# A change to a kernel

A Trainium2 kernel in Tile. Each change is traced through the code before it is run; then its result is given, and at the end why.

## The inputs

The reference program's inputs, by name, type and shape:

~~~text
x: float32 [4, 96, 64, 64]
L0_conv_ln_g: float32 [2, 96]
L0_conv_ln_b: float32 [2, 96]
L0_conv_in_w: float32 [2, 96, 384]
L0_conv_conv_w: float32 [2, 192, 4]
L0_conv_conv_b: float32 [2, 192]
L0_conv_xproj_w: float32 [2, 192, 38]
L0_conv_dt_w: float32 [2, 6, 192]
L0_conv_dt_b: float32 [2, 192]
L0_conv_A_log: float32 [2, 192, 16]
L0_conv_Dp: float32 [2, 192]
L0_conv_out_w: float32 [2, 192, 96]
L0_conv_gp_w: float32 [96, 96]
L0_conv_gp_b: float32 [96]
L0_conv_fus_w: float32 [96, 192]
L0_conv_fus_b: float32 [96]
L0_conv_bn_g: float32 [96]
L0_conv_bn_b: float32 [96]
L1_conv_in_w_a: float32 [192, 96]
L1_conv_conv_w_a: float32 [96, 1, 3, 3]
L1_conv_conv_b_a: float32 [96]
L1_conv_xproj_w_a: float32 [4, 22, 96]
L1_conv_dt_w_a: float32 [4, 96, 6]
L1_conv_dt_b_a: float32 [4, 96]
L1_conv_A_logs_a: float32 [384, 8]
L1_conv_Ds_a: float32 [384]
L1_conv_ln_g_a: float32 [96]
L1_conv_ln_b_a: float32 [96]
L1_conv_out_w_a: float32 [96, 96]
L1_conv_in_w_b: float32 [192, 96]
L1_conv_conv_w_b: float32 [96, 1, 3, 3]
L1_conv_conv_b_b: float32 [96]
L1_conv_xproj_w_b: float32 [4, 22, 96]
L1_conv_dt_w_b: float32 [4, 96, 6]
L1_conv_dt_b_b: float32 [4, 96]
L1_conv_A_logs_b: float32 [384, 8]
L1_conv_Ds_b: float32 [384]
L1_conv_ln_g_b: float32 [96]
L1_conv_ln_b_b: float32 [96]
L1_conv_out_w_b: float32 [96, 96]
L2_attn_w1: float32 [192, 96]
L2_attn_bn1_gamma: float32 [192]
L2_attn_bn1_beta: float32 [192]
L2_attn_bn1_mean: float32 [192]
L2_attn_bn1_var: float32 [192]
L2_attn_r: float32 [192, 192]
L2_attn_i: float32 [192, 192]
L2_attn_rb: float32 [192]
L2_attn_ib: float32 [192]
L2_attn_w2: float32 [96, 192]
L2_attn_bn2_gamma: float32 [96]
L2_attn_bn2_beta: float32 [96]
L2_attn_bn2_mean: float32 [96]
L2_attn_bn2_var: float32 [96]
L2_ffn_W1: float32 [384, 96]
L2_ffn_b1: float32 [384]
L2_ffn_W2: float32 [96, 384]
L2_ffn_b2: float32 [96]
L3_attn_Wqkv: float32 [96, 288]
L3_attn_bqkv: float32 [288]
L3_attn_Wff: float32 [96, 96]
L3_attn_bff: float32 [96]
L3_ffn_W1: float32 [384, 96]
L3_ffn_b1: float32 [384]
L3_ffn_W2: float32 [96, 384]
L3_ffn_b2: float32 [96]
~~~

## The kernel

This version passes the check below.

~~~python
from contextlib import ExitStack
import numpy as np
import concourse.bass as bass
import concourse.tile as tile
from concourse import mybir
from concourse._compat import with_exitstack
F32 = mybir.dt.float32
F16 = mybir.dt.float16
F8 = mybir.dt.float8e5
AF = mybir.ActivationFunctionType
ALU = mybir.AluOpType
PSUM = bass.MemoryType.PSUM
DRAM = bass.MemoryType.DRAM
NB, C, HW, L = 4, 96, 64, 4096
T, W = 1024, 512
NT, NW = L // T, L // W
DIN, NS0, RK = 192, 16, 6
NS1, NDIR = 8, 4
HID = 192
NF = 64
NHEAD, HD = 6, 16
FF = 384
EPS = 1e-5
def shape_constants():
    f = np.float32
    out = {}
    out["c_ident"] = np.eye(128, dtype=f)
    out["c_mean"] = np.full((C, 1), 1.0 / C, f)
    out["c_center"] = np.eye(C, dtype=f) - np.full((C, C), 1.0 / C, f)
    g = np.arange(C) // 3
    out["c_group"] = ((g[:, None] == g[None, :]) / 3.0).astype(f)
    hd = np.arange(C) // HD
    out["c_heads"] = ((hd[:, None] == hd[None, :]) * HD**-0.5).astype(f)
    p = np.arange(128)
    for name, n, ch in (("0", NS0, p % 8), ("1", NS1, p // NS1)):
        dl = 128 // n
        sel = np.zeros((C, C // dl, 128), f)
        for j in range(C // dl):
            sel[j * dl + ch, j, p] = 1.0
        out["c_sel" + name] = sel
        out["c_red" + name] = np.ascontiguousarray(sel.transpose(2, 1, 0))
    a = np.arange(NF, dtype=np.float64)
    th = 2 * np.pi * np.outer(a, a) / NF
    fwd = np.concatenate([np.cos(th), -np.sin(th)], 1) / NF
    out["c_fwd"] = np.concatenate([fwd, fwd], 0).astype(f)
    inv = np.block([[np.cos(th), -np.sin(th)], [-np.sin(th), -np.cos(th)]]) / NF
    out["c_inv"] = inv.astype(f)
    ph = 2 * np.pi * ((a[:, None, None] * (a[None, :, None] + NF * a[None, None, :])) % (NF * NF)) / (NF * NF)
    co, si = np.cos(ph), np.sin(ph)
    out["c_twid"] = np.concatenate(
        [np.concatenate([co, -si], 2), np.concatenate([si, co], 2)], 0
    ).astype(f)
    return out
V96 = {}
_n = 0
for _name, _k in (
    ("ln_g", 2), ("ln_b", 2), ("conv_b", 4), ("dt_b", 4), ("Dp", 4),
    ("gp_b", 1), ("fus_b", 1), ("bn_g", 1), ("bn_b", 1),
    ("s_conv_b", 2), ("s_dt_b", 8), ("s_Ds", 8), ("s_ln_g", 2), ("s_ln_b", 2),
    ("g1", 2), ("be1", 2), ("m1", 2), ("v1", 2), ("rd", 2), ("id", 2), ("rb", 2), ("ib", 2),
    ("g2", 1), ("be2", 1), ("m2", 1), ("v2", 1), ("fb2a", 1), ("fb2b", 1), ("bff", 1),
):
    V96[_name] = (_n, _k)
    _n += _k
NV96 = _n
def arrange(w):
    o = {}
    def cols(a):
        return np.asarray(a).reshape(-1, C).T
    def halves(a):
        return np.asarray(a).reshape(-1, 2, C).transpose(2, 0, 1).reshape(C, -1)
    v = {}
    p = "L0_conv_"
    v["ln_g"], v["ln_b"] = cols(w[p + "ln_g"]), cols(w[p + "ln_b"])
    v["conv_b"], v["dt_b"], v["Dp"] = halves(w[p + "conv_b"]), halves(w[p + "dt_b"]), halves(w[p + "Dp"])
    for n in ("gp_b", "fus_b", "bn_g", "bn_b"):
        v[n] = cols(w[p + n])
    q = "L1_conv_"
    s = ("_a", "_b")
    def both(n, f):
        return np.concatenate([f(w[q + n + x]) for x in s], 1)
    v["s_conv_b"] = both("conv_b", cols)
    v["s_dt_b"], v["s_Ds"] = both("dt_b", cols), both("Ds", cols)
    v["s_ln_g"], v["s_ln_b"] = both("ln_g", cols), both("ln_b", cols)
    r = "L2_attn_"
    for n, src in (("g1", "bn1_gamma"), ("be1", "bn1_beta"), ("m1", "bn1_mean"), ("v1", "bn1_var"),
                   ("rb", "rb"), ("ib", "ib")):
        v[n] = halves(w[r + src])
    v["rd"], v["id"] = halves(np.diagonal(w[r + "r"])), halves(np.diagonal(w[r + "i"]))
    for n, src in (("g2", "bn2_gamma"), ("be2", "bn2_beta"), ("m2", "bn2_mean"), ("v2", "bn2_var")):
        v[n] = cols(w[r + src])
    v["fb2a"], v["fb2b"] = cols(w["L2_ffn_b2"]), cols(w["L3_ffn_b2"])
    v["bff"] = cols(w["L3_attn_bff"])
    o["w_v96"] = np.concatenate([v[n] for n in V96], 1)
    o["w_in0"] = w[p + "in_w"].transpose(1, 0, 2)
    o["w_conv0"] = np.broadcast_to(w[p + "conv_w"].transpose(0, 2, 1)[None], (C + 1, 2, 4, DIN))
    o["w_bc0"] = w[p + "xproj_w"][:, :, RK:].reshape(2, 2, C, 2 * NS0).transpose(2, 0, 1, 3)
    o["w_xdt0"] = w[p + "xproj_w"][:, :, :RK].transpose(2, 0, 1)
    o["w_dt0"] = w[p + "dt_w"].transpose(1, 0, 2)
    o["w_alog0"] = w[p + "A_log"].reshape(2, DIN // 8, 8, NS0).transpose(3, 2, 0, 1).reshape(128, 2, DIN // 8)
    o["w_out0"] = w[p + "out_w"].reshape(2, 2, C, C).transpose(2, 0, 1, 3)
    o["w_gp"] = w[p + "gp_w"].T
    o["w_fus"] = w[p + "fus_w"].reshape(C, 2, C).transpose(2, 1, 0)
    o["w_in1"] = np.stack([w[q + "in_w" + x].T for x in s], 1)
    xq = np.stack([w[q + "xproj_w" + x] for x in s], 0)
    o["w_conv1"] = np.broadcast_to(
        np.stack([w[q + "conv_w" + x].reshape(C, 9).T for x in s], 0)[None], (C, 2, 9, C)
    )
    o["w_bc1"] = xq[:, :, RK:].transpose(3, 0, 1, 2)
    o["w_xdt1"] = xq[:, :, :RK].transpose(2, 0, 1, 3)
    o["w_dt1"] = np.stack([w[q + "dt_w" + x] for x in s], 0).transpose(3, 0, 1, 2)
    o["w_alog1"] = np.stack(
        [w[q + "A_logs" + x].reshape(NDIR, C * NS1 // 128, 128) for x in s], 0
    ).transpose(3, 0, 1, 2)
    o["w_out1"] = np.stack([w[q + "out_w" + x].T for x in s], 1)
    o["w_w1"] = w[r + "w1"].reshape(2, C, C).transpose(1, 0, 2)
    o["w_w2"] = w[r + "w2"].T.reshape(2, C, C).transpose(1, 0, 2)
    o["w_f1"] = np.stack([w[k + "W1"].T for k in ("L2_ffn_", "L3_ffn_")], 1)
    o["w_f2"] = np.stack([w[k + "W2"].T.reshape(3, 128, C) for k in ("L2_ffn_", "L3_ffn_")], 0).transpose(2, 0, 1, 3)
    o["w_fb1"] = np.stack([w[k + "b1"].reshape(3, 128) for k in ("L2_ffn_", "L3_ffn_")], 0).transpose(2, 0, 1)
    wq = np.concatenate([w["L3_attn_Wqkv"], w["L3_attn_bqkv"][None]], 0)
    o["w_q"] = wq[:, :C].T
    o["w_kv"] = wq[:, C:]
    o["w_ff"] = w["L3_attn_Wff"]
    return {n: np.ascontiguousarray(a) for n, a in o.items()}
class Common:
    def __init__(self, ctx, tc, w):
        nc = self.nc = tc.nc
        self.tc = tc
        self.w = w
        cp = self.cp = ctx.enter_context(tc.tile_pool(name="common", bufs=1))
        nc.scalar.preload_act_table_set("exp_and_others")
        self.v96 = self.load(cp, "w_v96")
        self.mean_w = self.load(cp, "c_mean")
        self.center_w = self.load(cp, "c_center")
        self.ident = self.load(cp, "c_ident")
        self.mhalf = cp.tile([128, T // 128], F32, name="mhalf")
        nc.vector.memset(self.mhalf, -0.5)
    def load(self, pool, name):
        src = self.w[name]
        t = pool.tile(list(src.shape), F32, name=name)
        self.nc.sync.dma_start(out=t, in_=src)
        return t
    def vec(self, name, i=0):
        at, n = V96[name]
        return self.v96[:, at + i:at + i + 1]
    def vecs(self, name):
        at, n = V96[name]
        return self.v96[:, at:at + n]
    def rsqrt(self, pool, src, eps, name):
        nc = self.nc
        p, n = src.shape
        ve = pool.tile([p, n], F32, tag=name + "_e", name=name + "_e")
        nc.vector.tensor_scalar(ve, src, eps, None, ALU.add)
        rs = pool.tile([p, n], F32, tag=name, name=name)
        nc.gpsimd.tensor_tensor(rs, ve, self.mhalf[:p, 0:n], ALU.pow)
        return rs
    def layer_norm(self, wk, ps, x, out):
        nc = self.nc
        width = x.shape[1]
        d = wk.tile([C, width], F32, tag="ln_d", name="ln_d", bufs=1)
        sq = wk.tile([C, width], F32, tag="ln_sq", name="ln_sq", bufs=1)
        n = width // 128
        vps = ps.tile([128, n], F32, tag="mm", name="ln_var")
        for at in range(0, width, W):
            cs = slice(at, at + W)
            mps = ps.tile([C, W], F32, tag="mm", name="ln_cent")
            nc.tensor.matmul(mps, self.center_w, x[:, cs], start=True, stop=True)
            nc.scalar.activation(sq[:, cs], mps, AF.Square)
            nc.scalar.copy(d[:, cs], mps)
            for j in range(at // 128, (at + W) // 128):
                nc.tensor.matmul(
                    vps[:, j:j + 1], sq[:, j * 128:(j + 1) * 128], self.mean_w, start=True, stop=True
                )
        rs = self.rsqrt(wk, vps, EPS, "ln_rs")
        for at in range(0, width, W):
            cs = slice(at, at + W)
            rps = ps.tile([C, W], F32, tag="mm", name="ln_rstd")
            for j in range(W // 128):
                q = at // 128 + j
                nc.tensor.matmul(
                    rps[:, j * 128:(j + 1) * 128], rs[:, q:q + 1].to_broadcast([128, C]), self.ident,
                    start=True, stop=True,
                )
            if out.dtype == F8:
                nc.vector.tensor_tensor(out[:, cs], d[:, cs], rps, ALU.mult, saturate=False)
            else:
                nc.vector.tensor_tensor(out[:, cs], d[:, cs], rps, ALU.mult)
class Scan:
    def __init__(self, k, wk, rep, ps, n_state, red, sel=None):
        self.k, self.nc = k, k.nc
        self.wk, self.rep, self.ps, self.red, self.sel = wk, rep, ps, red, sel
        self.ns, self.dl = n_state, 128 // n_state
        self.count = 0
    def spread_states(self, src):
        if self.ns == NS0:
            return bass.AP(src.tensor, src.offset, [(T, self.ns), (0, self.dl), (1, T)])
        return bass.AP(src.tensor, src.offset, [(0, self.dl), (T, self.ns), (1, T)])
    def spread_channels(self, src, j):
        at = src.offset + j * self.dl * T
        if self.ns == NS0:
            return bass.AP(src.tensor, at, [(0, self.ns), (T, self.dl), (1, T)])
        return bass.AP(src.tensor, at, [(T, self.dl), (0, self.ns), (1, T)])
    def states(self, dram):
        bc = self.wk.tile([128, 2, T], F32, tag="bc", name="bc")
        for m in range(2):
            self.nc.sync.dma_start(out=bc[:, m, :], in_=self.spread_states(dram[m * self.ns:(m + 1) * self.ns, :]))
        return bc
    def chunk(self, j, acol, delta, du_dram, delta_dram, bc, init, keep, yps, first, last, rev):
        nc = self.nc
        da = self.rep.tile([128, T], F32, tag="sc_a", name="sc_a")
        for at in range(0, T, W):
            cs = slice(at, at + W)
            dps = self.ps.tile([128, W], F32, tag="rep", name="rep_d", bufs=3)
            nc.tensor.matmul(dps, self.sel[:, j, :], delta[:, cs], start=True, stop=True)
            nc.scalar.activation(da[:, cs], dps, AF.Exp, scale=acol)
        h = self.rep.tile([128, T], F32, tag="sc_h", name="sc_h")
        nc.sync.dma_start(out=h, in_=self.spread_channels(du_dram, j))
        on = nc.gpsimd if self.count % 3 == 0 else nc.vector
        self.count += 1
        on.tensor_tensor(h, h, bc[:, 0, :], ALU.mult)
        if rev:
            nc.vector.tensor_tensor_scan(h[:, ::-1], da[:, ::-1], h[:, ::-1], init, ALU.mult, ALU.add)
        else:
            nc.vector.tensor_tensor_scan(h, da, h, init, ALU.mult, ALU.add)
        if keep is not None:
            nc.scalar.copy(keep, h[:, 0:1] if rev else h[:, T - 1:T])
        nc.gpsimd.tensor_tensor(h, h, bc[:, 1, :], ALU.mult)
        for at in range(0, T, W):
            cs = slice(at, at + W)
            nc.tensor.matmul(yps[:, cs], self.red[:, j, :], h[:, cs], start=first, stop=last)
@with_exitstack
def stage_mamba(ctx: ExitStack, k: Common, x: bass.AP, mid: bass.AP, bn: bass.AP):
    nc, tc = k.nc, k.tc
    wp = ctx.enter_context(tc.tile_pool(name="m_w", bufs=1))
    wk = ctx.enter_context(tc.tile_pool(name="m_wk", bufs=2))
    rep = ctx.enter_context(tc.tile_pool(name="m_rep", bufs=4))
    dr = ctx.enter_context(tc.tile_pool(name="m_dr", bufs=3, space=DRAM))
    ps = ctx.enter_context(tc.tile_pool(name="m_ps", bufs=3, space=PSUM))
    NCH = C // 8
    bc_w = k.load(wp, "w_bc0")
    xdt = k.load(wp, "w_xdt0")
    dt_w = k.load(wp, "w_dt0")
    acol = k.load(wp, "w_alog0")
    out_w = k.load(wp, "w_out0")
    gp_w = k.load(wp, "w_gp")
    fus_w = k.load(wp, "w_fus")
    red = k.load(wp, "c_red0")
    sc = Scan(k, wk, rep, ps, NS0, red, k.load(wp, "c_sel0"))
    nc.scalar.activation(acol, acol, AF.Exp)
    nc.vector.tensor_scalar(acol, acol, -1.0, None, ALU.mult)
    wdt = wp.tile([C, 2, 2, DIN], F32, name="wdt0")
    conv_w = wp.tile([C + 1, 2, 4, DIN], F32, name="conv_w0")
    z_w = wp.tile([C + 1, 2, DIN], F32, name="z_w0")
    dp_w = wp.tile([C, 2, 2, C], F32, name="dp_w0")
    with tc.tile_pool(name="m_ld", bufs=1) as ld:
        in_w = k.load(ld, "w_in0")
        taps = k.load(ld, "w_conv0")
        gl = ld.tile([C, C + 1], F32, name="gl")
        for i in range(2):
            for q in range(2):
                pw = ps.tile([C, DIN], F32, tag="mm", name="wdt_ps")
                nc.tensor.matmul(pw, xdt[:, i, q * C:(q + 1) * C], dt_w[:, i, :], start=True, stop=True)
                nc.vector.tensor_copy(wdt[:, i, q, :], pw)
                nc.vector.tensor_scalar(dp_w[:, i, q, :], k.ident[:C, :C], k.vec("Dp", i * 2 + q), None, ALU.mult)
            nc.vector.tensor_scalar(gl[:, 0:C], k.ident[:C, :C], k.vec("ln_g", i), None, ALU.mult)
            nc.vector.tensor_copy(gl[:, C:C + 1], k.vec("ln_b", i))
            pw = ps.tile([C + 1, 2 * DIN], F32, tag="mm", name="in_ps")
            nc.tensor.matmul(pw, gl, in_w[:, i, :], start=True, stop=True)
            for tap in range(4):
                nc.vector.tensor_tensor(conv_w[:, i, tap, :], pw[:, 0:DIN], taps[:, i, tap, :], ALU.mult)
            nc.vector.tensor_copy(z_w[:, i, :], pw[:, DIN:2 * DIN])
    stats = wp.tile([C, NB * L // W, 6], F32, name="bn_stats")
    hns = []
    for i in range(2):
        hn = wp.tile([C + 1, T + 3], F32, name="hn%d" % i)
        nc.vector.memset(hn[C:C + 1, :], 1.0)
        hns.append(hn)
    def before(i, t, s, hn, hn_prev):
        if t == 0:
            nc.vector.memset(hn[:, 0:3], 0.0)
        else:
            nc.vector.tensor_copy(hn[:, 0:3], hn_prev[:, T:T + 3])
        k.layer_norm(wk, ps, s, hn[0:C, 3:3 + T])
        xc = wk.tile([C, 2, T], F32, tag="xc", name="xc")
        sz = wk.tile([C, 2, T], F32, tag="sz", name="sz")
        delta = wk.tile([C, 2, T], F32, tag="delta", name="delta")
        bcs = wk.tile([2 * NS0, T], F32, tag="bcs", name="bcs")
        for q in range(2):
            for at in range(0, T, W):
                pz = ps.tile([C, W], F32, tag="mm", name="xc_ps")
                for tap in range(4):
                    nc.tensor.matmul(
                        pz, conv_w[:, i, tap, q * C:(q + 1) * C], hn[:, at + tap:at + tap + W],
                        start=tap == 0, stop=tap == 3,
                    )
                nc.scalar.activation(xc[:, q, at:at + W], pz, AF.Silu, bias=k.vec("conv_b", i * 2 + q))
        for q in range(2):
            for at in range(0, T, W):
                pz = ps.tile([C, W], F32, tag="mm", name="z_ps")
                nc.tensor.matmul(
                    pz, z_w[:, i, q * C:(q + 1) * C], hn[:, 3 + at:3 + at + W], start=True, stop=True
                )
                nc.scalar.activation(sz[:, q, at:at + W], pz, AF.Silu)
        for at in range(0, T, W):
            pb = ps.tile([2 * NS0, W], F32, tag="mm", name="bc_ps")
            for kk in range(2):
                nc.tensor.matmul(pb, bc_w[:, i, kk, :], xc[:, kk, at:at + W], start=kk == 0, stop=kk == 1)
            nc.scalar.copy(bcs[:, at:at + W], pb)
        bcd = dr.tile([2 * NS0, T], F32, tag="bcd", name="bcd")
        nc.sync.dma_start(out=bcd, in_=bcs)
        dds = []
        for q in range(2):
            for at in range(0, T, W):
                pd = ps.tile([C, W], F32, tag="mm", name="dt_ps")
                for kk in range(2):
                    nc.tensor.matmul(
                        pd, wdt[:, i, kk, q * C:(q + 1) * C], xc[:, kk, at:at + W], start=kk == 0, stop=kk == 1
                    )
                nc.scalar.activation(delta[:, q, at:at + W], pd, AF.Softplus, bias=k.vec("dt_b", i * 2 + q))
            du = wk.tile([C, T], F32, tag="du", name="du")
            nc.gpsimd.tensor_tensor(du, delta[:, q, :], xc[:, q, :], ALU.mult)
            dd = None
            ud = dr.tile([C, T], F32, tag="ud%d" % q, name="ud")
            nc.sync.dma_start(out=ud, in_=du)
            dds.append((dd, ud))
        return xc, sz, delta, dds, sc.states(bcd)
    def scans(i, t, ready, carry_prev, carry):
        xc, sz, delta, dds, bc = ready
        ys = []
        for q in range(2):
            yps = ps.tile([C, T], F32, tag="y", name="y_ps", bufs=1)
            for at in range(0, T, W):
                nc.tensor.matmul(yps[:, at:at + W], dp_w[:, i, q, :], xc[:, q, at:at + W], start=True, stop=False)
            for j in range(NCH):
                c = q * NCH + j
                sc.chunk(
                    j, acol[:, i, c:c + 1], delta[:, q, :], dds[q][1], dds[q][0], bc,
                    0.0 if t == 0 else carry_prev[:, c:c + 1],
                    None if t == NT - 1 else carry[:, c:c + 1], yps, False, j == NCH - 1, False,
                )
            y = wk.tile([C, T], F32, tag="yg%d" % q, name="yg", bufs=1)
            nc.vector.tensor_tensor(y, yps, sz[:, q, :], ALU.mult)
            ys.append(y)
        return ys
    def after(b, i, t, s, ys, gterm):
        for at in range(0, T, W):
            cs = slice(at, at + W)
            po = ps.tile([C, W], F32, tag="mm", name="out_ps")
            for q in range(2):
                nc.tensor.matmul(po, out_w[:, i, q, :], ys[q][:, cs], start=q == 0, stop=q == 1)
            nc.vector.tensor_tensor(s[:, cs], s[:, cs], po, ALU.add)
        if i == 1:
            for at in range(0, T, W):
                cs = slice(at, at + W)
                pf = ps.tile([C, W], F32, tag="mm", name="fus_ps")
                nc.tensor.matmul(pf, fus_w[:, 0, :], s[:, cs], start=True, stop=True)
                o = wk.tile([C, W], F32, tag="fused", name="fused")
                nc.scalar.activation(o, pf, AF.Identity, bias=gterm)
                nc.vector.bn_stats(stats[:, (b * L + t * T + at) // W, :], o)
                nc.sync.dma_start(out=mid[b, :, t * T + at:t * T + at + W], in_=o)
    def load_part(b, t):
        s = wk.tile([C, T], F32, tag="seq", name="seq", bufs=6)
        nc.sync.dma_start(out=s, in_=x[b, :, t * T:(t + 1) * T])
        if t == 0:
            images[b] = [[], wk.tile([C, L // W, 6], F32, tag="gp_st", name="gp_st"), None]
        parts, st, _ = images[b]
        parts.append(s)
        for r in range(T // W):
            nc.vector.bn_stats(st[:, t * (T // W) + r, :], s[:, r * W:(r + 1) * W])
        if t < NT - 1:
            return
        mv = wk.tile([C, 2], F32, tag="gp_mv", name="gp_mv")
        nc.vector.bn_aggr(mv, st.rearrange("p a b -> p (a b)"))
        gps = ps.tile([C, 1], F32, tag="mm", name="gp_ps")
        nc.tensor.matmul(gps, gp_w, mv[:, 0:1], start=True, stop=True)
        gp = wk.tile([C, 1], F32, tag="gp", name="gp")
        nc.scalar.activation(gp, gps, AF.Relu, bias=k.vec("gp_b"))
        gps2 = ps.tile([C, 1], F32, tag="mm", name="gp_ps2")
        nc.tensor.matmul(gps2, fus_w[:, 1, :], gp, start=True, stop=True)
        gterm = wk.tile([C, 1], F32, tag="gterm", name="gterm")
        nc.vector.tensor_tensor(gterm, gps2, k.vec("fus_b"), ALU.add)
        images[b][2] = gterm
    turns = [(b, i, t) for b in range(NB) for i in range(2) for t in range(NT)]
    images = {}
    def prepare(n):
        b, i, t = turns[n]
        if i == 0:
            load_part(b, t)
        return before(i, t, images[b][0][t], hns[n % 2], hns[(n + 1) % 2])
    ready = prepare(0)
    carry_prev = None
    for n, (b, i, t) in enumerate(turns):
        soon = prepare(n + 1) if n + 1 < len(turns) else None
        carry = wk.tile([128, 2 * NCH], F32, tag="carry", name="carry")
        ys = scans(i, t, ready, carry_prev, carry)
        after(b, i, t, images[b][0][t], ys, images[b][2])
        ready, carry_prev = soon, carry
    mv = wp.tile([C, 2], F32, name="bn_mv")
    nc.vector.bn_aggr(mv, stats.rearrange("p a b -> p (a b)"))
    rs = k.rsqrt(wp, mv[:, 1:2], EPS, "bn_rs")
    nc.vector.tensor_tensor(bn[:, 0:1], rs, k.vec("bn_g"), ALU.mult)
    sm = wp.tile([C, 1], F32, name="bn_sm")
    nc.vector.tensor_tensor(sm, mv[:, 0:1], bn[:, 0:1], ALU.mult)
    nc.vector.tensor_tensor(bn[:, 1:2], k.vec("bn_b"), sm, ALU.subtract)
@with_exitstack
def stage_ss2d(ctx: ExitStack, k: Common, x: bass.AP, mid: bass.AP, bn: bass.AP, mid2: bass.AP):
    nc, tc = k.nc, k.tc
    wp = ctx.enter_context(tc.tile_pool(name="s_w", bufs=1))
    big = ctx.enter_context(tc.tile_pool(name="s_big", bufs=1))
    wk = ctx.enter_context(tc.tile_pool(name="s_wk", bufs=2))
    rep = ctx.enter_context(tc.tile_pool(name="s_rep", bufs=4))
    dr = ctx.enter_context(tc.tile_pool(name="s_dr", bufs=3, space=DRAM))
    ps = ctx.enter_context(tc.tile_pool(name="s_ps", bufs=3, space=PSUM))
    NCH = C // 16
    PW = HW + 2
    in_w = k.load(wp, "w_in1")
    conv_w = k.load(wp, "w_conv1")
    bc_w = k.load(wp, "w_bc1")
    xdt = k.load(wp, "w_xdt1")
    dt_w = k.load(wp, "w_dt1")
    acol = k.load(wp, "w_alog1")
    out_w = k.load(wp, "w_out1")
    group = k.load(wp, "c_group")
    red = k.load(wp, "c_red1")
    sc = Scan(k, wk, rep, ps, NS1, red, k.load(wp, "c_sel1"))
    nc.scalar.activation(acol, acol, AF.Exp)
    nc.vector.tensor_scalar(acol, acol, -1.0, None, ALU.mult)
    wdt = wp.tile([C, 2, NDIR, C], F32, name="wdt1")
    dsum = wp.tile([C, 2], F32, name="dsum")
    for i in range(2):
        for tap in range(9):
            nc.vector.tensor_tensor(conv_w[:, i, tap, :], conv_w[:, i, tap, :], in_w[:, i, 0:C], ALU.mult)
        for d in range(NDIR):
            pw = ps.tile([C, C], F32, tag="mm", name="wdt_ps")
            nc.tensor.matmul(pw, xdt[:, i, d, :], dt_w[:, i, d, :], start=True, stop=True)
            nc.vector.tensor_copy(wdt[:, i, d, :], pw)
        nc.vector.tensor_reduce(dsum[:, i:i + 1], k.vecs("s_Ds")[:, i * 4:i * 4 + 4], mybir.AxisListType.X, ALU.add)
    xp = wp.tile([C, PW, PW], F32, name="xp")
    nc.gpsimd.memset(xp, 0.0)
    def rows(r, n):
        return xp[:, 1 + r:1 + r + n, 1:1 + HW]
    def before(i, d, t, src):
        delta = wk.tile([C, T], F32, tag="delta", name="delta")
        bcs = wk.tile([2 * NS1, T], F32, tag="bcs", name="bcs")
        for at in range(0, T, W):
            cs = slice(t * T + at, t * T + at + W)
            pb = ps.tile([2 * NS1, W], F32, tag="mm", name="bc_ps")
            nc.tensor.matmul(pb, bc_w[:, i, d, :], src[:, cs], start=True, stop=True)
            nc.scalar.copy(bcs[:, at:at + W], pb)
        bcd = dr.tile([2 * NS1, T], F32, tag="bcd", name="bcd")
        nc.sync.dma_start(out=bcd, in_=bcs)
        for at in range(0, T, W):
            cs = slice(t * T + at, t * T + at + W)
            pd = ps.tile([C, W], F32, tag="mm", name="dt_ps")
            nc.tensor.matmul(pd, wdt[:, i, d, :], src[:, cs], start=True, stop=True)
            nc.scalar.activation(delta[:, at:at + W], pd, AF.Softplus, bias=k.vec("s_dt_b", i * 4 + d))
        du = wk.tile([C, T], F32, tag="du", name="du")
        nc.gpsimd.tensor_tensor(du, delta, src[:, t * T:(t + 1) * T], ALU.mult)
        dd = None
        ud = dr.tile([C, T], F32, tag="ud", name="ud")
        nc.sync.dma_start(out=ud, in_=du)
        return delta, dd, ud, sc.states(bcd)
    for b in range(NB):
        x0 = big.tile([C, L], F32, tag="x0", name="x0")
        st = wk.tile([C, L // W, 6], F32, tag="gn_st", name="gn_st")
        for t in range(L // W):
            cs = slice(t * W, (t + 1) * W)
            nc.sync.dma_start(out=x0[:, cs], in_=mid[b, :, cs])
            xr = wk.tile([C, W], F32, tag="xr", name="xr")
            nc.sync.dma_start(out=xr, in_=x[b, :, cs])
            nc.scalar.activation(x0[:, cs], x0[:, cs], AF.Identity, scale=bn[:, 0:1], bias=bn[:, 1:2])
            nc.gpsimd.tensor_tensor(x0[:, cs], x0[:, cs], xr, ALU.add)
            nc.vector.bn_stats(st[:, t, :], x0[:, cs])
        mv = wk.tile([C, 2], F32, tag="gn_mv", name="gn_mv")
        nc.vector.bn_aggr(mv, st.rearrange("p a b -> p (a b)"))
        gm_ps = ps.tile([C, 1], F32, tag="mm", name="gm_ps")
        nc.tensor.matmul(gm_ps, group, mv[:, 0:1], start=True, stop=True)
        gm = wk.tile([C, 1], F32, tag="gm", name="gm")
        nc.vector.tensor_copy(gm, gm_ps)
        dm = wk.tile([C, 1], F32, tag="dm", name="dm")
        nc.vector.tensor_tensor(dm, mv[:, 0:1], gm, ALU.subtract)
        gq = wk.tile([C, 1], F32, tag="gq", name="gq")
        nc.vector.scalar_tensor_tensor(gq, dm, dm, mv[:, 1:2], ALU.mult, ALU.add)
        gv_ps = ps.tile([C, 1], F32, tag="mm", name="gv_ps")
        nc.tensor.matmul(gv_ps, group, gq, start=True, stop=True)
        grs = k.rsqrt(wk, gv_ps, EPS, "gn_rs")
        for r in range(0, HW, 8):
            nc.vector.tensor_scalar(
                rows(r, 8), x0[:, r * HW:(r + 8) * HW].rearrange("p (h w) -> p h w", w=HW), gm, grs,
                ALU.subtract, ALU.mult,
            )
        for i in range(2):
            xc = big.tile([C, L], F32, tag="xc", name="xc")
            sz = big.tile([C, L], F32, tag="sz", name="sz")
            for r in range(0, HW, 8):
                pa = ps.tile([C, W], F32, tag="mm", name="xc_ps")
                for tap in range(9):
                    nc.tensor.matmul(
                        pa, conv_w[:, i, tap, :], xp[:, r + tap // 3:r + tap // 3 + 8, tap % 3:tap % 3 + HW],
                        start=tap == 0, stop=tap == 8,
                    )
                nc.scalar.activation(xc[:, r * HW:(r + 8) * HW], pa, AF.Silu, bias=k.vec("s_conv_b", i))
            for r in range(0, HW, 8):
                pz = ps.tile([C, W], F32, tag="mm", name="z_ps")
                nc.tensor.matmul(pz, in_w[:, i, C:2 * C], rows(r, 8), start=True, stop=True)
                nc.scalar.activation(sz[:, r * HW:(r + 8) * HW], pz, AF.Silu)
            xct = big.tile([C, L], F32, tag="xct", name="xct")
            nc.scalar.copy(xct.rearrange("p (w h) -> p w h", h=HW), xc.rearrange("p (h w) -> p w h", w=HW))
            ysum = big.tile([C, L], F32, tag="ysum", name="ysum")
            nc.vector.tensor_scalar(ysum, xc, dsum[:, i:i + 1], None, ALU.mult)
            turns = [(d, NT - 1 - n if d >= 2 else n, n) for d in (0, 2, 1, 3) for n in range(NT)]
            def prepare(n):
                d, t, _ = turns[n]
                return before(i, d, t, xct if d % 2 else xc)
            ready = prepare(0)
            carry_prev = None
            for n, (d, t, step) in enumerate(turns):
                soon = prepare(n + 1) if n + 1 < len(turns) else None
                delta, dd, ud, bc = ready
                carry = wk.tile([128, NCH], F32, tag="carry", name="carry")
                yps = ps.tile([C, T], F32, tag="y", name="y_ps", bufs=1)
                for j in range(NCH):
                    sc.chunk(
                        j, acol[:, i, d, j:j + 1], delta, ud, dd, bc,
                        0.0 if step == 0 else carry_prev[:, j:j + 1],
                        None if step == NT - 1 else carry[:, j:j + 1], yps, j == 0, j == NCH - 1, d >= 2,
                    )
                if d % 2:
                    n_w = T // HW
                    view = ysum.rearrange("p (h w) -> p w h", w=HW)[:, n_w * t:n_w * (t + 1), :]
                    nc.vector.tensor_tensor(view, view, yps.rearrange("p (w h) -> p w h", h=HW), ALU.add)
                else:
                    cs = slice(t * T, (t + 1) * T)
                    nc.vector.tensor_tensor(ysum[:, cs], ysum[:, cs], yps, ALU.add)
                ready, carry_prev = soon, carry
            for t in range(L // W):
                cs = slice(t * W, (t + 1) * W)
                yn = wk.tile([C, W], F32, tag="yn", name="yn")
                k.layer_norm(wk, ps, ysum[:, cs], yn)
                nc.scalar.activation(yn, yn, AF.Identity, scale=k.vec("s_ln_g", i), bias=k.vec("s_ln_b", i))
                nc.gpsimd.tensor_tensor(yn, yn, sz[:, cs], ALU.mult)
                po = ps.tile([C, W], F32, tag="mm", name="out_ps")
                nc.tensor.matmul(po, out_w[:, i, :], yn, start=True, stop=True)
                if i == 0:
                    nc.scalar.copy(rows(8 * t, 8), po.rearrange("p (h w) -> p h w", w=HW))
                else:
                    nc.vector.tensor_tensor(x0[:, cs], x0[:, cs], po, ALU.add)
                    nc.sync.dma_start(out=mid2[b, :, cs], in_=x0[:, cs])
@with_exitstack
def stage_tokens(ctx: ExitStack, k: Common, mid2: bass.AP, out: bass.AP):
    nc, tc = k.nc, k.tc
    wp = ctx.enter_context(tc.tile_pool(name="t_w", bufs=1))
    big = ctx.enter_context(tc.tile_pool(name="t_big", bufs=1))
    wk = ctx.enter_context(tc.tile_pool(name="t_wk", bufs=2))
    ps = ctx.enter_context(tc.tile_pool(name="t_ps", bufs=3, space=PSUM))
    fwd = k.load(wp, "c_fwd")
    inv = k.load(wp, "c_inv")
    w2 = k.load(wp, "w_w2")
    heads = k.load(wp, "c_heads")
    w_q = k.load(wp, "w_q")
    w_kv = k.load(wp, "w_kv")
    w_ff = k.load(wp, "w_ff")
    s1 = k.rsqrt(wp, k.vecs("v1"), EPS, "bn1_rs")
    nc.vector.tensor_tensor(s1, s1, k.vecs("g1"), ALU.mult)
    w1n = wp.tile([C, 2, C + 1], F32, name="w1n")
    nc.sync.dma_start(out=w1n[:, :, 0:C], in_=k.w["w_w1"])
    sm = wp.tile([C, 2], F32, name="bn1_sm")
    nc.vector.tensor_tensor(sm, k.vecs("m1"), s1, ALU.mult)
    nc.vector.tensor_tensor(w1n[:, :, C], k.vecs("be1"), sm, ALU.subtract)
    w1t = wp.tile([C + 1, HID], F32, name="w1t")
    for q in range(2):
        nc.vector.tensor_scalar(w1n[:, q, 0:C], w1n[:, q, 0:C], s1[:, q:q + 1], None, ALU.mult)
        pt = ps.tile([C + 1, C], F32, tag="mm", name="w1_ps")
        nc.tensor.matmul(pt, w1n[:, q, :], k.ident[:C, :C], start=True, stop=True)
        nc.vector.tensor_copy(w1t[:, q * C:(q + 1) * C], pt)
    s2 = k.rsqrt(wp, k.vec("v2"), EPS, "bn2_rs")
    nc.vector.tensor_tensor(s2, s2, k.vec("g2"), ALU.mult)
    b2 = wp.tile([C, 1], F32, name="bn2_b")
    nc.vector.tensor_tensor(b2, k.vec("m2"), s2, ALU.mult)
    nc.vector.tensor_tensor(b2, k.vec("be2"), b2, ALU.subtract)
    nid = wp.tile([C, 2], F32, name="nid")
    nc.vector.tensor_scalar(nid, k.vecs("id"), -1.0, None, ALU.mult)
    f1 = wp.tile([C, 2, FF], F8, name="f1")
    f2 = wp.tile([128, 2, 3, C], F8, name="f2")
    fb1 = wp.tile([128, 2, 3], F32, name="fb1")
    fb2 = wp.tile([C, 2], F32, name="fb2")
    with tc.tile_pool(name="t_ld", bufs=1) as ld:
        nc.scalar.activation(f1, k.load(ld, "w_f1"), AF.Copy, saturate=False)
        nc.scalar.activation(f2, k.load(ld, "w_f2"), AF.Copy, saturate=False)
        fb1q = ld.tile([128, 2, 3], F8, name="fb1q")
        nc.vector.tensor_copy(fb1q, k.load(ld, "w_fb1"), saturate=False)
        nc.vector.tensor_copy(fb1, fb1q)
        fb2q = ld.tile([C, 2], F8, name="fb2q")
        for i, n in enumerate(("fb2a", "fb2b")):
            nc.vector.tensor_copy(fb2q[:, i:i + 1], k.vec(n), saturate=False)
        nc.vector.tensor_copy(fb2, fb2q)
    twid = wp.tile([128, NF, 128], F32, name="c_twid")
    for g in range(4):
        nc.sync.dma_start(out=twid[:, g * 16:(g + 1) * 16, :], in_=k.w["c_twid"][:, g * 16:(g + 1) * 16, :])
    def spectral(t):
        xl = big.tile([C + 1, L], F32, tag="xl", name="xl")
        nc.gpsimd.memset(xl[C:C + 1, :], 1.0)
        for r in range(NW):
            cs = slice(r * W, (r + 1) * W)
            k.layer_norm(wk, ps, t[:, cs], xl[0:C, cs])
        xv = xl.rearrange("p (a n) -> p n a", n=NF)
        h = big.tile([128, C, NF], F32, tag="hz", name="h")
        for g in range(NF // 4):
            ph = ps.tile([128, 4, C], F32, tag="fa", name="h_ps")
            for j in range(4):
                for q in range(2):
                    nc.tensor.matmul(
                        ph[q * 64:(q + 1) * 64, j, :], xv[:, g * 4 + j, :], w1t[:, q * C:(q + 1) * C],
                        start=True, stop=True,
                    )
            nc.scalar.activation(h.rearrange("p c n -> p n c")[:, g * 4:(g + 1) * 4, :], ph, AF.Relu)
        fa = []
        for q in range(2):
            a = big.tile([128, C, NF], F32, tag="fa", name="fa", bufs=2)
            fa.append(a)
            for g in range(C // 8):
                pa = ps.tile([128, 8, NF], F32, tag="fa", name="fa_ps")
                for j in range(8):
                    for ri in range(2):
                        nc.tensor.matmul(
                            pa[ri * 64:(ri + 1) * 64, j, :], h[q * 64:(q + 1) * 64, g * 8 + j, :],
                            fwd[q * 64:(q + 1) * 64, ri * 64:(ri + 1) * 64], start=True, stop=True,
                        )
                if g % 2:
                    nc.scalar.copy(a[:, g * 8:(g + 1) * 8, :], pa)
                else:
                    nc.vector.tensor_copy(a[:, g * 8:(g + 1) * 8, :], pa)
        zw = big.tile([128, C, NF], F32, tag="hz", name="zw")
        for g in range(NF // 4):
            zs = []
            for q in range(2):
                px = ps.tile([C, 4, 128], F32, tag="fb", name="x_ps", bufs=2)
                for j in range(4):
                    nc.tensor.matmul(
                        px[:, j, :], fa[q][:, :, g * 4 + j], twid[:, g * 4 + j, :], start=True, stop=True
                    )
                u = wk.tile([C, 4, 128], F32, tag="u", name="u")
                nc.scalar.activation(
                    u[:, :, 0:64], px[:, :, 64:128], AF.Identity, scale=nid[:, q:q + 1], bias=k.vec("rb", q)
                )
                nc.scalar.activation(
                    u[:, :, 64:128], px[:, :, 0:64], AF.Identity, scale=k.vec("id", q), bias=k.vec("ib", q)
                )
                z = wk.tile([C, 4, 128], F32, tag="z%d" % q, name="z")
                nc.vector.scalar_tensor_tensor(z, px, k.vec("rd", q), u, ALU.mult, ALU.add)
                nc.vector.tensor_scalar(z, z, 0.0, None, ALU.max)
                zs.append(z)
            pw = ps.tile([128, 4, C], F32, tag="fb", name="zw_ps", bufs=2)
            for j in range(4):
                for q in range(2):
                    nc.tensor.matmul(pw[:, j, :], zs[q][:, j, :], w2[:, q, :], start=q == 0, stop=q == 1)
            nc.scalar.copy(zw.rearrange("p c n -> p n c")[:, g * 4:(g + 1) * 4, :], pw)
        bz = big.tile([128, C, NF], F32, tag="fa", name="bz", bufs=2)
        for g in range(C // 8):
            pb = ps.tile([128, 8, NF], F32, tag="fa", name="bz_ps")
            for j in range(8):
                for ri in range(2):
                    nc.tensor.matmul(
                        pb[ri * 64:(ri + 1) * 64, j, :], zw[:, g * 8 + j, :], inv[:, ri * 64:(ri + 1) * 64],
                        start=True, stop=True,
                    )
            if g % 2:
                nc.scalar.copy(bz[:, g * 8:(g + 1) * 8, :], pb)
            else:
                nc.vector.tensor_copy(bz[:, g * 8:(g + 1) * 8, :], pb)
        tv = t.rearrange("p (a n) -> p n a", n=NF)
        for g in range(NF // 8):
            po = ps.tile([C, 8, NF], F32, tag="fa", name="o_ps")
            for j in range(8):
                nc.tensor.matmul(
                    po[:, j, :], bz[:, :, g * 8 + j], twid[:, g * 8 + j, 0:64], start=True, stop=True
                )
            o = wk.tile([C, 8, NF], F32, tag="o", name="o")
            nc.scalar.activation(o, po, AF.Identity, scale=s2, bias=b2)
            view = tv[:, g * 8:(g + 1) * 8, :]
            nc.vector.tensor_tensor(view, view, o, ALU.add)
    def ffn(t, i, dst):
        for r in range(NW):
            cs = slice(r * W, (r + 1) * W)
            xq = wk.tile([C, W], F8, tag="xq", name="xq")
            k.layer_norm(wk, ps, t[:, cs], xq)
            hq = wk.tile([128, 3, W], F8, tag="hq", name="hq")
            for j in range(3):
                pf = ps.tile([128, W], F32, tag="mm", name="f1_ps")
                nc.tensor.matmul(pf, f1[:, i, j * 128:(j + 1) * 128], xq, start=True, stop=True)
                y = wk.tile([128, W], F16, tag="fy", name="fy")
                nc.scalar.copy(y, pf)
                nc.vector.tensor_scalar(y, y, fb1[:, i, j:j + 1], 0.0, ALU.add, ALU.max)
                nc.gpsimd.tensor_copy(hq[:, j, :], y, saturate=False)
            po = ps.tile([C, W], F32, tag="mm", name="f2_ps")
            for j in range(3):
                nc.tensor.matmul(po, f2[:, i, j, :], hq[:, j, :], start=j == 0, stop=j == 2)
            o = wk.tile([C, W], F16, tag="fo", name="fo")
            nc.scalar.copy(o, po)
            nc.vector.tensor_scalar(o, o, fb2[:, i:i + 1], None, ALU.add)
            nc.gpsimd.tensor_tensor(t[:, cs], t[:, cs], o, ALU.add)
            if dst is not None:
                nc.sync.dma_start(out=dst[:, cs], in_=t[:, cs])
    def attention(t):
        xl = big.tile([C + 1, L], F32, tag="xl", name="xl")
        nc.gpsimd.memset(xl[C:C + 1, :], 1.0)
        psv = ps.tile([C, C], F32, tag="fb", name="vk_ps", bufs=2)
        for r in range(NW):
            cs = slice(r * W, (r + 1) * W)
            k.layer_norm(wk, ps, t[:, cs], xl[0:C, cs])
            for g in range(2):
                pk = ps.tile([128, 2, 2 * C], F32, tag="fa", name="kv_ps")
                for j in range(2):
                    at = r * W + (g * 2 + j) * 128
                    nc.tensor.matmul(pk[:, j, :], xl[:, at:at + 128], w_kv, start=True, stop=True)
                kv = wk.tile([128, 2, 2 * C], F32, tag="kv", name="kv")
                if g:
                    nc.scalar.copy(kv, pk)
                else:
                    nc.vector.tensor_copy(kv, pk)
                for j in range(2):
                    n = (r * 2 + g) * 2 + j
                    nc.tensor.matmul(
                        psv, kv[:, j, C:2 * C], kv[:, j, 0:C], start=n == 0, stop=n == L // 128 - 1
                    )
        vk = wk.tile([C, C], F32, tag="vk", name="vk")
        nc.vector.tensor_tensor(vk, psv, heads, ALU.mult)
        pm = ps.tile([C, C], F32, tag="mm", name="m_ps")
        nc.tensor.matmul(pm, vk, w_ff, start=True, stop=True)
        m = wk.tile([C, C], F32, tag="m", name="m")
        nc.vector.tensor_copy(m, pm)
        pq = ps.tile([C + 1, C], F32, tag="mm", name="qm_ps")
        nc.tensor.matmul(pq, w_q, m, start=True, stop=True)
        qm = wk.tile([C + 1, C], F32, tag="qm", name="qm")
        nc.vector.tensor_copy(qm, pq)
        for r in range(NW):
            cs = slice(r * W, (r + 1) * W)
            po = ps.tile([C, W], F32, tag="mm", name="at_ps")
            nc.tensor.matmul(po, qm, xl[:, cs], start=True, stop=True)
            nc.vector.scalar_tensor_tensor(t[:, cs], po, k.vec("bff"), t[:, cs], ALU.add, ALU.add)
    for b in range(NB):
        t = big.tile([C, L], F32, tag="t", name="t", bufs=2)
        for r in range(4):
            nc.sync.dma_start(out=t[:, r * 1024:(r + 1) * 1024], in_=mid2[b, :, r * 1024:(r + 1) * 1024])
        spectral(t)
        ffn(t, 0, None)
        attention(t)
        ffn(t, 1, out[b])
@with_exitstack
def kernel_body(ctx: ExitStack, tc: tile.TileContext, x: bass.AP, w: dict, out: bass.AP):
    k = Common(ctx, tc, w)
    dp = ctx.enter_context(tc.tile_pool(name="mids", bufs=1, space=DRAM))
    mid = dp.tile([NB, C, L], F32, name="mid")
    mid2 = dp.tile([NB, C, L], F32, name="mid2")
    bn = k.cp.tile([C, 2], F32, name="bn_scale")
    stage_mamba(k, x, mid, bn)
    stage_ss2d(k, x, mid, bn, mid2)
    stage_tokens(k, mid2, out)
def kernel(**inputs):
    import concourse.bacc as _bacc
    from concourse.bass_utils import run_bass_kernel_spmd as _run
    nc = _bacc.Bacc("TRN2", target_bir_lowering=False, num_devices=1)
    given = {n: np.asarray(a) for n, a in inputs.items()}
    arrays = {"x": np.ascontiguousarray(given.pop("x")).reshape(NB, C, L)}
    arrays.update(arrange(given))
    arrays.update(shape_constants())
    arrays = {f"in_{n}_dram": a for n, a in arrays.items()}
    aps = {
        n[3:-5]: nc.dram_tensor(n, a.shape, mybir.dt.from_np(a.dtype), kind="ExternalInput").ap()
        for n, a in arrays.items()
    }
    out = nc.dram_tensor("out_0_dram", (NB, C, L), F32, kind="ExternalOutput").ap()
    with tile.TileContext(nc) as tc:
        kernel_body(tc, aps.pop("x"), aps, out)
    r = _run(nc, [arrays], core_ids=[0])
    return r.results[0]["out_0_dram"].reshape(NB, C, HW, HW)
~~~

## The check

Each version is built for the chip and then run in the instruction-level simulator with its race detector on. The run must end, and the outputs must be finite and agree with the reference within bounds. A version can fail by a data race, a semaphore race, a deadlock, NaN or inf, wrong values, a read of memory that it has not written, or a refusal by the build. The simulator fills memory that was never written with NaN and refuses most reads of bytes that still belong to an earlier tile. Tile gives a tile its slot at its first write; tiles of one tag take their slots in the order in which the code first writes them, while other ready work may be reordered; a deadlock over slots is found when the kernel is built.

## Change 1, to the kernel above

~~~diff
--- before.py
+++ after.py
@@ -212,7 +212,8 @@
         for at in range(0, T, W):
             cs = slice(at, at + W)
             dps = self.ps.tile([128, W], F32, tag="rep", name="rep_d", bufs=3)
-            nc.tensor.matmul(dps, self.sel[:, j, :], delta[:, cs], start=True, stop=True)
+            g = j * self.dl // 32 * 32
+            nc.tensor.matmul(dps, self.sel[g:g + 32, j, :], delta[g:g + 32, cs], start=True, stop=True)
             nc.scalar.activation(da[:, cs], dps, AF.Exp, scale=acol)
         h = self.rep.tile([128, T], F32, tag="sc_h", name="sc_h")
         nc.sync.dma_start(out=h, in_=self.spread_channels(du_dram, j))
@@ -226,9 +227,13 @@
         if keep is not None:
             nc.scalar.copy(keep, h[:, 0:1] if rev else h[:, T - 1:T])
         nc.gpsimd.tensor_tensor(h, h, bc[:, 1, :], ALU.mult)
+        g = j * self.dl // 32 * 32
+        first = first and j * self.dl % 32 == 0
         for at in range(0, T, W):
             cs = slice(at, at + W)
-            nc.tensor.matmul(yps[:, cs], self.red[:, j, :], h[:, cs], start=first, stop=last)
+            nc.tensor.matmul(
+                yps[g:g + 32, cs], self.red[:, j, g:g + 32], h[:, cs], start=first, stop=last, skip_group_check=True
+            )
 @with_exitstack
 def stage_mamba(ctx: ExitStack, k: Common, x: bass.AP, mid: bass.AP, bn: bass.AP):
     nc, tc = k.nc, k.tc
@@ -331,13 +336,16 @@
         for q in range(2):
             yps = ps.tile([C, T], F32, tag="y", name="y_ps", bufs=1)
             for at in range(0, T, W):
-                nc.tensor.matmul(yps[:, at:at + W], dp_w[:, i, q, :], xc[:, q, at:at + W], start=True, stop=False)
+                nc.tensor.matmul(
+                    yps[:, at:at + W], dp_w[:, i, q, :], xc[:, q, at:at + W], start=True, stop=False,
+                    skip_group_check=True,
+                )
             for j in range(NCH):
                 c = q * NCH + j
                 sc.chunk(
                     j, acol[:, i, c:c + 1], delta[:, q, :], dds[q][1], dds[q][0], bc,
                     0.0 if t == 0 else carry_prev[:, c:c + 1],
-                    None if t == NT - 1 else carry[:, c:c + 1], yps, False, j == NCH - 1, False,
+                    None if t == NT - 1 else carry[:, c:c + 1], yps, False, j % 4 == 3, False,
                 )
             y = wk.tile([C, T], F32, tag="yg%d" % q, name="yg", bufs=1)
             nc.vector.tensor_tensor(y, yps, sz[:, q, :], ALU.mult)
@@ -524,7 +532,7 @@
                     sc.chunk(
                         j, acol[:, i, d, j:j + 1], delta, ud, dd, bc,
                         0.0 if step == 0 else carry_prev[:, j:j + 1],
-                        None if step == NT - 1 else carry[:, j:j + 1], yps, j == 0, j == NCH - 1, d >= 2,
+                        None if step == NT - 1 else carry[:, j:j + 1], yps, True, j * 16 % 32 == 16, d >= 2,
                     )
                 if d % 2:
                     n_w = T // HW
~~~

### Trace

**Step 1. The diff, hunk by hunk.**
- `Scan.chunk`, first part: `g = j * self.dl // 32 * 32`. The `rep_d` matmul now contracts over 32 partitions, `self.sel[g:g + 32, j, :]` against `delta[g:g + 32, cs]`. Its output is still `dps` [128, 512], tag `rep`, 3 slots.
- `Scan.chunk`, second part: `g` again, `first` narrowed by `j * self.dl % 32 == 0`. The output becomes `yps[g:g + 32, cs]`, the stationary operand `self.red[:, j, g:g + 32]`, with `skip_group_check=True`.
- `stage_mamba.scans`: the `dp_w` matmul gets `skip_group_check=True`; `last` becomes `j % 4 == 3`.
- `stage_ss2d`: `first` is passed as `True`, `last` as `j * 16 % 32 == 16`.
- No tag, tile size, DMA or semaphore is altered.

**Step 2. Does the 32-row slice hold every nonzero row of `sel`?**
`sel[j * dl + ch, j, p] = 1.0`.
- Mamba: `dl` = 128/16 = 8, `ch = p % 8`, j = 0..11. For j = 0 the rows are 0..7 and g = 0; for j = 5, rows 40..47 and g = 32; for j = 11, rows 88..95 and g = 64.
- SS2D: `dl` = 16, `ch = p // 8`, j = 0..5. For j = 0, rows 0..15, g = 0; j = 3, rows 48..63, g = 32; j = 5, rows 80..95, g = 64.

Both 8 and 16 divide 32, so no chunk straddles a slice. The dropped rows contributed zero times a finite delta. The greatest bound is 96, the height of `delta` and `sel`. The replicated values stay the same.

**Step 3. Are the operands legal for the array?**
Stationary and moving operands both start at partition g, which is 0, 32 or 64, and K = 32. The Trainium skill, on TensorE, gives small-K packing with operands at `32i:32i+32`, the row group following from the start partition. The output is 128 columns at partition 0, one 2 KiB bank. For `yps`, K = 128 with M = 32 at output partition 0, 32 or 64; this is the column-tile form, placed by the output's start partition. The code already gives matmuls slices without a position in `spectral`: `ph[q * 64:(q + 1) * 64, j, :]`, and operands `h[q * 64:(q + 1) * 64, ...]`. In mamba `delta` is the view `delta[:, q, :]`; slicing its first dimension keeps dim 0 as one row per partition.

**Step 4. Can different row tiles collide in one bank?**
The new `rep_d` matmuls do use different row tiles: in mamba, j = 3 is row tile 0 and j = 4 is row tile 32. Two row tiles writing one bank × quadrant together is an error. Each `dps` fills a bank of its own, and within one bank there is exactly one matmul per tile (`start=True, stop=True`). Trips through the slots: j = 3 takes two, j = 4 the next two, so the third slot is followed by the first again. A slot returns only after `nc.scalar.activation(da[:, cs], dps, AF.Exp, scale=acol)` has read it, and that activation waits on the earlier matmul's completion. The later row tile therefore finds the bank idle.

For `yps`, the seed has K = 96 from partition 0 and the chunks K = 128 from partition 0. There is no second row tile in that bank, only column tiles, which may share a bank on disjoint partitions.

**Step 5. Does `red` lose outputs?**
`c_red` is `sel.transpose(2, 1, 0)`, shape [128, C // dl, C]. For chunk j its nonzero columns are j·dl to j·dl + dl − 1, inside `g:g + 32` by step 2. Column c of the slice lands on partition g + c, channel g + c. Columns outside the slice used to add zeros. The sum per channel is unchanged provided the accumulation flags are right.

**Step 6. Flags in mamba.**
For q = 0 the seed writes `yps[:, 0:512]` and `yps[:, 512:1024]`, each a full bank, with `start=True`. It clears and then sets the bits on quadrants 0, 1 and 2. Every chunk passes `False`, so `first` stays false: j = 0..3 add to partitions 0..31, j = 4..7 to 32..63, j = 8..11 to 64..95. `last` is true at 3, 7 and 11, each quadrant's final chunk; the skill says that flag has no observable effect on the bits. The seed's one group is closed in three pieces. `skip_group_check=True` is set on both the seed and the chunk calls. The definition of that argument is not printed, so its acceptance is left open. The order seed then chunk is held by overlapping writes to the same tile.

**Step 7. Flags in SS2D.**
`first` = True and (16j % 32 == 0):

| j | g | start | stop |
|---|---|---|---|
| 0 | 0 | yes | no |
| 1 | 0 | no | yes |
| 2 | 32 | yes | no |
| 3 | 32 | no | yes |
| 4 | 64 | yes | no |
| 5 | 64 | no | yes |

Could the start at j = 2 clear the bits of quadrant 0 between j = 0 and j = 1, if the scheduler moves it ahead? The Trainium skill, on PSUM, measures the zero region as the bank × the quadrants the matmul writes, with groups in different quadrants of one bank independent. Here M = 32 from a 32-aligned partition, so exactly one quadrant is cleared. Within a pair, j = 0 and j = 1 write the same region and keep their order. All 96 partitions of both banks are overwritten before the read, so no leftover from the preceding `yps` survives.

**Step 8. Readers and slot reuse of `yps`.**
In mamba the reader is `nc.vector.tensor_tensor(y, yps, sz[:, q, :], ALU.mult)`; in SS2D it is the addition into `ysum`. Each covers all three quadrants, so it depends on the last writer of each, all on TensorE. Matmuls complete in program order. With `bufs=1`, the next `yps` takes its slot at its first write: the full seed in mamba, `yps[0:32, 0:512]` in SS2D. That write waits for the release of the whole tile, so the later quadrant writes stand behind it on the same queue. VectorE is not in the bank while they run.

**Step 9. Slots and space.**
Mamba's PSUM stays 3 `mm` + 3 `rep` + 2 for `y` = 8 banks. The order of first writes is as before, so no new slot cycle appears.

**Step 10. Weighing.**
No fault was found. The riskiest access is the SS2D start on `yps[g:g + 32, cs]` in a bank where other quadrants hold sums; `g = j * self.dl // 32 * 32` closes it by keeping each group to one whole quadrant. What remains is a refusal by the build over the tile shape or the group argument. The forecast is a pass.

Verdict before the run: it passes the check (chance of passing: 88 in 100).

### Result

The version passed the check.

## Why change 1 passed

A near version read memory that it had not written, or went out of bounds:

~~~text
RuntimeError: Attempt to read data for psum tensor y_ps_16481 (id: 2353) accessed memory that's potentially conflicting with
  - y_ps_15945 (line 337, id: 2290)
~~~

From that version to this one:

~~~diff
--- before.py
+++ after.py
@@ -346,9 +346,8 @@
                     j, acol[:, i, c:c + 1], delta[:, q, :], dds[q][1], dds[q][0], bc,
                     0.0 if t == 0 else carry_prev[:, c:c + 1],
-                    None if t == NT - 1 else carry[:, c:c + 1], yps, False, j == NCH - 1, False,
+                    None if t == NT - 1 else carry[:, c:c + 1], yps, False, j % 4 == 3, False,
                 )
             y = wk.tile([C, T], F32, tag="yg%d" % q, name="yg", bufs=1)
-            for g in range(0, C, 32):
-                nc.vector.tensor_tensor(y[g:g + 32, :], yps[g:g + 32, :], sz[g:g + 32, q, :], ALU.mult)
+            nc.vector.tensor_tensor(y, yps, sz[:, q, :], ALU.mult)
             ys.append(y)
         return ys
@@ -534,5 +533,5 @@
                         j, acol[:, i, d, j:j + 1], delta, ud, dd, bc,
                         0.0 if step == 0 else carry_prev[:, j:j + 1],
-                        None if step == NT - 1 else carry[:, j:j + 1], yps, j == 0, j == NCH - 1, d >= 2,
+                        None if step == NT - 1 else carry[:, j:j + 1], yps, True, j * 16 % 32 == 16, d >= 2,
                     )
                 if d % 2:
~~~

It holds because each quadrant of the SS2D accumulator gets its own first matmul. Chunks now write only `yps[g:g + 32, cs]`, and by the Trainium skill's PSUM page a starting matmul clears written-bits only in the bank and the quadrants that it writes. A start at j = 0 alone would leave partitions 32 to 95 to be added onto what the bank held. The call passes `True`, and `first = first and j * self.dl % 32 == 0` keeps it for j = 0, 2 and 4, where g is 0, 32 and 64.

The near version passed `j == 0`, so j = 2 and j = 4 opened their quadrants without a start. Its message names a read for one `y_ps` in conflict with an earlier one. The ids tell which, if they count PSUM tiles: from the last mamba `y_ps`, 24 `rep_d`, 2 `out_ps`, 2 `fus_ps`, 8 `wdt_ps`, 2 group-norm tiles, 8 `xc_ps`, 8 `z_ps` and 8 from two `prepare` calls make 62, so SS2D's first `y_ps` is 63 later, and 2353 − 2290 = 63. The reading instruction is not named; it is likely the accumulating matmul at j = 2. Mamba needs no such start: its 96-row seed opens all three quadrants.

The trace in hindsight. The forecast was right. Step 7 decided it: its table puts a start on j = 0, 2 and 4, and its remark that no leftover of the preceding `yps` survives is what the near version's run bears out. Step 6 gives the matching reason for mamba. Step 6 left the acceptance of `skip_group_check` open, since its definition is not printed, and step 10 kept a build refusal over the tile shape or that argument as the remaining doubt; the pass settles both for the build and the simulator. Step 4's claim that row tiles do not meet in one bank rests on the code's slot reuse; a chip run is not run.

To carry over. When an accumulating matmul's output is narrowed to one 32-partition quadrant, and the region is not set to 0.0 by a VectorE memset first with no start on any matmul (trn2), check that in each bank of the tile every quadrant gets its own start, or a full-height seed, because a start opens only the bank and the quadrants it writes.
